# A change to a kernel

A Trainium2 kernel in raw Bass. Each change is traced through the code before it is run; then its result is given, and at the end why.

## The inputs

From the reference program:

~~~python
kernel_name = 'mk_gnn_preln_d2_gnn_r16_6123b6'
~~~

The reference program's inputs, by name, type and shape:

~~~text
x: float32 [3125, 256]
src: int32 [100000]
dst: int32 [100000]
edge_weight: float32 [100000]
L0_gnn_W1: float32 [256, 256]
L0_gnn_b1: float32 [256]
L0_gnn_g1: float32 [256]
L0_gnn_be1: float32 [256]
L0_gnn_W2: float32 [256, 256]
L0_gnn_b2: float32 [256]
L0_gnn_g2: float32 [256]
L0_gnn_be2: float32 [256]
L0_gnn_Wp: float32 [256, 256]
L0_gnn_bp: float32 [256]
L1_gnn_W1: float32 [256, 512]
L1_gnn_attn_l1: float32 [8, 64]
L1_gnn_attn_r1: float32 [8, 64]
L1_gnn_W2: float32 [512, 256]
L1_gnn_attn_l2: float32 [1, 256]
L1_gnn_attn_r2: float32 [1, 256]
~~~

## The kernel

This version passes the check below. Parts that the changes do not touch are left out, as marked.

~~~python
from contextlib import ExitStack
import concourse.bass as bass
from concourse import mybir
F32 = mybir.dt.float32
I32 = mybir.dt.int32
BF16 = mybir.dt.bfloat16
ALU = mybir.AluOpType
ACT = mybir.ActivationFunctionType
AX = mybir.AxisListType.X
P = 128
N = 3125
NB = 25
NP = NB * P
LAST = N - (NB - 1) * P
E = 100000
CH = 256
NC = 391
EP = NC * CH
J = EP // P
EFULL = (P - 1) * J
NS = E // CH + NB
D = 256
BIG = 1.0e30
EPS = 1e-5
class Eng:
    def __init__(self, sem):
        self.sem, self.n, self.q, self.seen = sem, 0, [], {}
    def need(self, *toks):
        for t in toks:
            if t is None:
                continue
            sem, v = t
            if self.seen.get(id(sem), 0) < v:
                self.seen[id(sem)] = v
                self.q.append(lambda e, sem=sem, v=v: e.wait_ge(sem, v))
    def do(self, f, *toks):
        self.need(*toks)
        self.n += 1
        self.q.append(lambda e: f(e).then_inc(self.sem, 1))
        return self.sem, self.n
    def raw(self, f, *toks):
        self.need(*toks)
        self.q.append(f)
    def replay(self, e):
        for f in self.q:
            f(e)
class Landing:
    def __init__(self, sem):
        self.sem, self.n = sem, 0
    def go(self, eng, f, *toks):
        eng.need(*toks)
        self.n += 16
        eng.q.append(lambda e: f(e).then_inc(self.sem, 16))
        return self.sem, self.n
def program(nc, x, src, dst, ew, w1, b1, g1, be1, w2, b2, g2, be2, wp, bp,
            gw1, al1, ar1, gw2, al2, ar2, out):
    ctx = ExitStack()
    with ctx:
        def sb(name, shape, dt=F32):
            return ctx.enter_context(nc.sbuf_tensor(name, shape, dt))
        def psum(name, shape):
            return ctx.enter_context(nc.psum_tensor(name, shape, F32))
        def sem(name):
            return ctx.enter_context(nc.semaphore(name))
        def dram(name, shape, dt=F32):
            return nc.dram_tensor(name, shape, dt).ap()
        V, T, A, G, S = (Eng(sem(f"s_{n}")) for n in "vtags")
        lands = {}
        def land(name):
            if name not in lands:
                lands[name] = Landing(sem(f"l_{name}"))
            return lands[name]
        t0 = dram("t0", [NP, D])
        t1 = dram("t1", [NP, D])
        t2 = dram("t2", [NP, 2 * D])
        t3 = dram("t3", [NP, D])
        el_d = dram("el_d", [NP, 8])
        el2_d = dram("el2_d", [NP, 1])
        h_d = dram("h_d", [EP, 8])
        h2_d = dram("h2_d", [EP, 1])
        ex_d = dram("ex_d", [NC, P, 16])
        ex2_d = dram("ex2_d", [NC, P, 2])
        es_d = dram("es_d", [NC, CH], I32)
        ed_d = dram("ed_d", [NC, CH], I32)
        edp_d = dram("edp_d", [EP + 2], I32)
        ewt_d = dram("ewt_d", [NC, CH])
        a0 = sb("a0", [P, 13000])
        a1 = sb("a1", [P, NB, D])
        xres = sb("xres", [P, NB, D])
        a3 = sb("a3", [P, 6400])
        src_n = sb("src_n", [P, J], I32)
        dst_n = sb("dst_n", [P, J], I32)
        w_n = a3[:, 1000:1000 + J]
        nh = sb("nh", [P, J])
        negh = sb("negh", [P, J])
        negt = sb("negt", [P, J])
        dl = sb("dl", [P, 2, 512])
        ndl = sb("ndl", [P, 2, 512])
        wsl = sb("wsl", [P, 2, 512])
        srci = sb("srci", [P, 2, 512], I32)
        br = sb("br", [4, P], I32)
        cr = sb("cr", [4, P], I32)
        w1s = sb("w1s", [P, 2, D])
        w2s = sb("w2s", [P, 2, D])
# ... lines 105 to 108 left out
        att1 = sb("att1", [P, 2, 512])
        att2 = sb("att2", [P, 2, D])
        iota = sb("iota", [P, P])
        iotab = sb("iotab", [P, P], BF16)
        ident = sb("ident", [P, P])
        ones = sb("ones", [P, P])
        upper = sb("upper", [P, P])
        ioc = sb("ioc", [P, 32])
        sio = sb("sio", [P, 4])
        small = sb("small", [P, 512])
        smalli = sb("smalli", [P, 64], I32)
        ends = sb("ends", [1, 2], I32)
        oh = sb("oh", [P, 4, 2, P])
        oht = sb("oht", [P, 2, P])
        exb = sb("exb", [P, 8, 16])
        yt = sb("yt", [P, 2, 512])
        stat = sb("stat", [P, NB, 6])
        mv = sb("mv", [P, NB, 2])
        rstd = sb("rstd", [P, NB])
        nmr = sb("nmr", [P, NB])
        elr = sb("elr", [P, NB, 16])
        den = sb("den", [P, NB, 8])
        sidx = sb("sidx", [P, NB], I32)
        deg = sb("deg", [P, NB])
        acol = sb("acol", [P, 4])
        ct = sb("ct", [8, 2, P + 1])
        cin = sb("cin", [P, 8])
        big0, big1 = psum("big0", [P, 1024]), psum("big1", [P, 1024])
        pbig = [big0, big1]
        tp = [psum("tp0", [P, 512]), psum("tp1", [P, 512])]
        mp = [psum("mp0", [P, 512]), psum("mp1", [P, 512])]
        def bc(ap, shape):
            return ap.to_broadcast(shape)
        c_i = G.do(lambda e: e.iota(iota[:, :], [[1, P]], base=0, channel_multiplier=0, allow_small_or_imprecise_dtypes=True))
        c_ib = G.do(lambda e: e.iota(iotab[:, :], [[1, P]], base=0, channel_multiplier=0, allow_small_or_imprecise_dtypes=True))
        c_ic = G.do(lambda e: e.iota(ioc[:, :], [[1, 32]], base=0, channel_multiplier=0, allow_small_or_imprecise_dtypes=True))
        c_s = G.do(lambda e: e.iota(sio[:, :], [[P, 4]], base=0, channel_multiplier=1, allow_small_or_imprecise_dtypes=True))
        c_z = G.do(lambda e: e.memset(ident[:, :], 0.0))
        c_id = G.do(lambda e: e.affine_select(out=ident[:, :], in_=ident[:, :], compare_op=ALU.not_equal, fill=1.0, base=0,
                                              pattern=[[-1, P]], channel_multiplier=1), c_z)
        c_on = G.do(lambda e: e.memset(ones[:, :], 1.0))
        c_zu = G.do(lambda e: e.memset(upper[:, :], 0.0))
        c_up = G.do(lambda e: e.affine_select(out=upper[:, :], in_=upper[:, :], compare_op=ALU.is_ge, fill=1.0, base=0,
                                              pattern=[[-1, P]], channel_multiplier=1), c_zu)
        ce = G.do(lambda e: e.memset(ends[:, 0:1], -1))
        ce = G.do(lambda e: e.memset(ends[:, 1:2], 5000), ce)
        m1 = V.do(lambda e: e.memset(dst_n[:, :], 4000))
        m2 = V.do(lambda e: e.memset(src_n[:, :], 0))
        m3 = V.do(lambda e: e.memset(w_n, 0.0))
        m4 = V.do(lambda e: e.memset(xres[:, NB - 1, :], 0.0))
        def nat(t, d, name, dep):
            lt = None
            for lo, p0, pn in ((0, 0, P - 1), (EFULL, P - 1, 1)):
                n = J if pn > 1 else E - EFULL
                lt = land(name).go(S, lambda e, lo=lo, p0=p0, pn=pn, n=n: e.dma_start(
                    t[p0:p0 + pn, 0:n], d[lo:lo + pn * n].rearrange("(p n) -> p n", n=n)), dep)
            return lt
        d_dst = nat(dst_n, dst, "dst", m1)
        half = 12
        d_x = land("x").go(S, lambda e: e.dma_start(xres[:, 0:half, :], x[0:half * P, :].rearrange("(b p) n -> p b n", p=P)))
        d_src = nat(src_n, src, "src", m2)
        d_w = nat(w_n, ew, "w", m3)
        land("x").go(S, lambda e: e.dma_start(xres[:, half:NB - 1, :], x[half * P:(NB - 1) * P, :].rearrange("(b p) n -> p b n", p=P)))
# ... lines 172 to 189 left out
        cnt = small[:, 0:NB]
# ... lines 191 to 213 left out
        for i, (name, d, dep) in enumerate((("rs", es_d, d_es), ("rd", ed_d, d_ed), ("rw", ewt_d, d_ew))):
# ... lines 215 to 231 left out
        for f, dep, tab in ((rsf, v_rs, srci), (rdf, v_rd, dl), (a0[:, 2048:3072], rows["rw"], wsl)):
# ... lines 233 to 242 left out
        for i, (q, tab) in enumerate(((bs, br), (cs, cr))):
            t = T.do(lambda e, q=q, i=i: e.transpose(banks[i][0:4, 0:P], q, ident[:, :]), v_tab)
            v_reg = V.do(lambda e, i=i, tab=tab: e.tensor_copy(tab[:, :], banks[i][0:4, 0:P]), t)
        def stats(b, ap, *deps):
            s = V.do(lambda e: e.bn_stats(stat[:, b, :], ap), *deps)
            return V.do(lambda e: e.bn_aggr(mv[:, b, :], stat[:, b, :]), s)
        def scales(dep):
            s = V.do(lambda e: e.tensor_scalar(nmr[:, :], mv[:, :, 1], EPS, None, ALU.add), dep)
            s = A.do(lambda e: e.activation(rstd[:, :], nmr[:, :], ACT.Sqrt), s)
            s = V.do(lambda e: e.reciprocal(rstd[:, :], rstd[:, :]), s)
            s = V.do(lambda e: e.tensor_tensor(nmr[:, :], mv[:, :, 0], rstd[:, :], ALU.mult), s)
            return V.do(lambda e: e.tensor_scalar(nmr[:, :], nmr[:, :], -1.0, None, ALU.mult), s)
        def norm(b, o, i, func, *deps):
            return A.do(lambda e: e.activation(o, i, func, bias=nmr[:, b:b + 1], scale=rstd[:, b:b + 1]), *deps)
        GRP = 5
        def store(t, name, b, tok):
            if b % GRP == GRP - 1:
                return land(name).go(S, lambda e: e.dma_start(
                    t[(b - GRP + 1) * P:(b + 1) * P, :].rearrange("(b p) n -> p b n", p=P), a1[:, b - GRP + 1:b + 1, :]), tok)
            return None
        for b in range(NB):
            v = stats(b, xres[:, b, :], d_x)
        v = scales(v)
        for b in range(NB):
            a = norm(b, a1[:, b, :], xres[:, b, :], ACT.Relu, v)
            tab_ready = store(t0, "t0", b, a) or None
        NR = 6
        ring_free = [None] * 8
        oh_free = [None] * 4
        ps_free = [None, None]
        ex_free = [None] * 8
        regs = {}
        def block_of(e, s):
            if s % 4 == 0:
                if "b" not in regs:
                    regs["b"] = [e.alloc_register(f"rb{i}") for i in range(4)]
                k = s // P
                e.load(regs["b"], br[k:k + 1, s % P:s % P + 4])
            return e.snap(regs["b"][s % 4], min_val=0, max_val=NB - 1)
        def chunk_of(e, s):
            if s % 4 == 0:
                if "c" not in regs:
                    regs["c"] = [e.alloc_register(f"rc{i}") for i in range(4)]
                k = s // P
                e.load(regs["c"], cr[k:k + 1, s % P:s % P + 4])
            return e.snap(regs["c"][s % 4], min_val=0, max_val=NC - 1)
        def aggregate(name, table, mode, acc, start, side=None):
            F = 512 if mode == "heads" else 256
            W = {"weights": 256, "heads": 520, "one": 257}[mode]
            nr = NR
            exd = {"heads": ex_d, "one": ex2_d}.get(mode)
            ew_ = 16 if mode == "heads" else 2
            pend = None
            done = start
            for s in range(NS):
                r = s % nr
                buf = [a3[:, (2 * r + k) * 512:(2 * r + k) * 512 + F] for k in range(2)]
                if exd is not None:
                    q = s % 8
                    x_in = land(f"ex{q}").go(S, lambda e, s=s, q=q: e.dma_start(
                        exb[:, q, 0:ew_], exd[bass.ds(chunk_of(e, s), 1), :, :].rearrange("o p f -> (o p) f")), ex_free[q], start, v_reg)
                for k in range(2):
                    g_in = land(f"g{r}").go(G, lambda e, s=s, k=k, buf=buf: e.indirect_dma_start(
                        out=buf[k], out_offset=None, in_=table,
                        in_offset=bass.IndirectOffsetOnAxis(ap=srci[:, k, s:s + 1], axis=0)), ring_free[r], start, v_tab)
                so = s % 4
                oks = []
                for k in range(2):
                    o = oh[:, so, k, :]
                    if mode == "heads":
                        a = A.do(lambda e, s=s, k=k: e.activation(oht[:, k, :], iota[:, :], ACT.Abs, bias=ndl[:, k, s:s + 1]),
                                 v_ndl, c_i, oh_free[so])
                        ok = A.do(lambda e, k=k, o=o: e.activation(o, oht[:, k, :], ACT.Relu, bias=1.0, scale=-1.0), a)
                    else:
                        sc = wsl[:, k, s:s + 1] if mode == "weights" else exb[:, s % 8, k:k + 1]
                        ok = V.do(lambda e, s=s, k=k, o=o, sc=sc: e.tensor_scalar(o, iota[:, :], dl[:, k, s:s + 1], sc, ALU.is_equal, ALU.mult),
                                  v_tab, c_i, oh_free[so], x_in if exd is not None else None)
                    oks.append(ok)
                if mode == "heads":
                    for k in range(2):
                        bv = buf[k].rearrange("p (h d) -> p h d", h=8)
                        mk = V.do(lambda e, k=k, bv=bv, s=s: e.tensor_tensor(
                            bv, bv, bc(exb[:, s % 8, 8 * k:8 * k + 8].rearrange("p (h o) -> p h o", o=1), [P, 8, 64]), ALU.mult), g_in, x_in)
                        oks.append(mk)
                if pend is not None:
                    done = pend()
                pp = pbig[s % 2]
                t = None
                for k in range(2):
                    t = T.do(lambda e, pp=pp, so=so, k=k, buf=buf: e.matmul(pp[:, 0:F], oh[:, so, k, :], buf[k], start=(k == 0), stop=(k == 1)),
                             *oks, g_in, ps_free[s % 2])
                if mode != "weights":
                    for k in range(2):
                        rhs = exb[:, s % 8, 8 * k:8 * k + 8] if mode == "heads" else ones[:, 0:1]
                        off = 512 if mode == "heads" else 256
                        t = T.do(lambda e, pp=pp, so=so, k=k, rhs=rhs, off=off: e.matmul(
                            pp[:, 512:512 + W - off], oh[:, so, k, :], rhs, start=(k == 0), stop=(k == 1)), x_in)
                ring_free[r] = t
                oh_free[so] = t
                if exd is not None:
                    ex_free[s % 8] = t
                def evac(s=s, t=t, pp=pp):
                    def add(e):
                        b = block_of(e, s)
                        d = acc[:, bass.ds(b * W, W)]
                        if mode == "one":
                            d = acc[:, bass.ds(b * W, 256)]
                            return e.tensor_tensor(d, d, pp[:, 0:256], ALU.add)
                        return e.tensor_tensor(d, d, pp[:, 0:W], ALU.add)
                    tok = V.do(add, t, done, v_reg)
                    if mode == "one":
                        def add2(e):
                            b = e.snap(regs["b"][s % 4], min_val=0, max_val=NB - 1)
                            d = acc[:, bass.ds(b * W + 256, 1)]
                            return e.tensor_tensor(d, d, pp[:, 512:513], ALU.add)
                        tok = V.do(add2)
                    ps_free[s % 2] = tok
                    return tok
                pend = evac
                if side is not None:
                    side(s)
            return pend()
        dn = [0]
        tfree, mfree, yfree = [None, None], [None, None], [None, None]
        def dense(inp, K, ws, Nc, dep, extra=0):
            i = dn[0] % 2
            dn[0] += 1
            for k in range(K):
                t = T.do(lambda e, k=k: e.transpose(tp[i][:, P * k:P * (k + 1)], inp[:, P * k:P * (k + 1)], ident[:, :]),
                         dep, c_id, tfree[i])
            c = A.do(lambda e: e.activation(yt[:, i, 0:P * K], tp[i][:, 0:P * K], ACT.Copy), t, yfree[i])
            tfree[i] = c
            for k in range(K):
                t = T.do(lambda e, k=k: e.matmul(mp[i][:, 0:Nc], yt[:, i, P * k:P * (k + 1)], ws[:, k, 0:Nc],
                                                 start=(k == 0), stop=(k == K - 1)), c, d_wt, mfree[i])
            if extra:
                for k in range(K):
                    t = T.do(lambda e, k=k: e.matmul(pbig[i][:, 0:extra], yt[:, i, P * k:P * (k + 1)], ws[:, k, Nc:Nc + extra],
                                                     start=(k == 0), stop=(k == K - 1)))
            yfree[i] = t
            return i, t
        a1f = a1[:, :, :].rearrange("p b n -> p (b n)")
        hb = a0[:, 6400:12800].rearrange("p (b n) -> p b n", n=D)
        lo = a0[:, 0:J]
        hi = a0[:, 800:800 + J]
        dti = a0[:, 1600:1600 + J].bitcast(I32)
        ohl = a0[:, 2400:2400 + 2 * 1024].bitcast(BF16).rearrange("p (u j d) -> p u j d", u=2, j=16)
        ohh = a0[:, 5000:5000 + 2 * 256].bitcast(BF16).rearrange("p (u j d) -> p u j d", u=2, j=16)
        hst = {"free": [None, None], "t": None}
        def bits():
            v = V.do(lambda e: e.tensor_scalar(dti, dst_n[:, :], 127, None, ALU.bitwise_and), v_reg)
            v = V.do(lambda e: e.tensor_copy(lo, dti), v)
            v = V.do(lambda e: e.tensor_scalar(dti, dst_n[:, :], 7, None, ALU.arith_shift_right), v)
            hst["v"] = V.do(lambda e: e.tensor_copy(hi, dti), v)
# ... lines 397 to 412 left out
        d_t0 = land("t0").sem, land("t0").n
        tok = aggregate("l0", t0, "weights", a1f, d_t0, histogram)
# ... lines 415 to 424 left out
        tfree[0] = tfree[1] = mfree[0] = v_sidx
        def conv_dense(tok, ws, ib, last):
            for b in range(NB):
                i, t = dense(a1[:, b, :], 2, ws, D, tok)
                v = V.do(lambda e, i=i, b=b: e.tensor_tensor(hb[:, b, :], mp[i][:, 0:D], vec[:, ib, :], ALU.add), t)
                mfree[i] = v
                v = stats(b, hb[:, b, :], v)
            v = scales(v)
            toks = []
            for b in range(NB):
                a = norm(b, hb[:, b, :], hb[:, b, :], ACT.Identity, v)
                g = V.do(lambda e, b=b: e.tensor_tensor(hb[:, b, :], hb[:, b, :], vec[:, ib + 1, :], ALU.mult), a)
                toks.append(V.do(lambda e, b=b: e.tensor_tensor(hb[:, b, :], hb[:, b, :], vec[:, ib + 2, :], ALU.add), g))
            outs = []
            for b in range(NB):
                outs.append(A.do(lambda e, b=b: e.activation(a1[:, b, :], hb[:, b, :], ACT.Gelu), toks[b]))
                if last is not None:
                    store(last, "t1", b, outs[-1])
            return outs
        conv_dense(tok, w1s, 0, t1)
        d_t1 = land("t1").sem, land("t1").n
        dpn = a0[:, 0:J].bitcast(I32)
        dnn = a0[:, 800:800 + J].bitcast(I32)
        def flags():
            land("dp").go(S, lambda e: e.dma_start(dpn, edp_d[0:EP].rearrange("(p n) -> p n", n=J)), d_edp, tok)
            l = land("dp").go(S, lambda e: e.dma_start(dnn, edp_d[2:EP + 2].rearrange("(p n) -> p n", n=J)), d_edp, tok)
            V.do(lambda e: e.tensor_tensor(nh[:, :], dst_n[:, :], dpn, ALU.is_equal), l)
            v = V.do(lambda e: e.tensor_tensor(negt[:, :], dst_n[:, :], dnn, ALU.is_equal))
            V.do(lambda e: e.tensor_scalar(negh[:, :], nh[:, :], BIG, -BIG, ALU.mult, ALU.add), v)
            v = V.do(lambda e: e.tensor_scalar(negt[:, :], negt[:, :], BIG, -BIG, ALU.mult, ALU.add), v)
            for i, q in enumerate((nh, negh, negt)):
                v2 = V.do(lambda e, i=i, q=q: e.tensor_reduce(acol[:, i:i + 1], q[:, :], AX, ALU.min), v)
            return v2
        v_fl = flags()
        z = V.do(lambda e: e.memset(a3[:, :], 0.0), tok)
        land("hz").go(S, lambda e: e.dma_start(h_d.rearrange("e h -> (e h)").rearrange("(p n) -> p n", p=P), a3[:, 0:J * 8]), z)
        d_hz = land("hz").go(S, lambda e: e.dma_start(h2_d.rearrange("e h -> (e h)").rearrange("(p n) -> p n", p=P), a3[:, 0:J]), z)
        ring_free[0:NR] = [d_hz] * NR
        f = v_fl
        for k in range(2):
            for i in range(2):
                f = V.do(lambda e, k=k, i=i: e.tensor_tensor(a0[:, 2000:2512], gw1s[:, k, 0:512], att1[:, i, :], ALU.mult), d_wt, f)
                f = V.do(lambda e, k=k, i=i: e.tensor_reduce(gw1s[:, k, 512 + 8 * i:520 + 8 * i],
                                                             a0[:, 2000:2512].rearrange("p (h d) -> p h d", h=8), AX, ALU.add), f)
        for k in range(4):
            for i in range(2):
                f = V.do(lambda e, k=k, i=i: e.tensor_tensor(a0[:, 2000:2256], gw2s[:, k, 0:D], att2[:, i, :], ALU.mult), f)
                f = V.do(lambda e, k=k, i=i: e.tensor_reduce(gw2s[:, k, D + i:D + i + 1], a0[:, 2000:2256], AX, ALU.add), f)
        v_fold = f
        tok = aggregate("l1", t1, "weights", a1f, d_t1)
        outs = conv_dense(tok, w2s, 3, None)
        for b in range(NB):
            i, t = dense(a1[:, b, :], 2, wps, D, outs[b])
            v = V.do(lambda e, i=i, b=b: e.tensor_tensor(hb[:, b, :], mp[i][:, 0:D], vec[:, 6, :], ALU.add), t)
            mfree[i] = v
            v = V.do(lambda e, b=b: e.tensor_tensor(xres[:, b, :], xres[:, b, :], hb[:, b, :], ALU.add), v)
            v = stats(b, xres[:, b, :], v)
        v = scales(v)
        stage = a3[:, 0:2048].rearrange("p (u n) -> p u n", n=512)
        sfree = [None] * 4
        for b in range(NB):
            a = norm(b, a1[:, b, :], xres[:, b, :], ACT.Relu, v)
            i, t = dense(a1[:, b, :], 2, gw1s, 512, a, 16)
            T.need(v_fold)
            u = b % 4
            c = V.do(lambda e, i=i, u=u: e.tensor_copy(stage[:, u, :], mp[i][:, :]), t, sfree[u])
            c = V.do(lambda e, i=i, b=b: e.tensor_copy(elr[:, b, :], pbig[i][:, 0:16]))
            mfree[i] = c
            sfree[u] = land(f"st{u}").go(S, lambda e, b=b, u=u: e.dma_start(t2[b * P:(b + 1) * P, :], stage[:, u, :]), c)
        d_el = land("el").go(S, lambda e: e.dma_start(el_d.rearrange("(b p) h -> p b h", p=P), elr[:, :, 0:8]), c)
        t2_ready = list(sfree)
        for u in range(4):
            ring_free[u] = sfree[u]
        def carry(lcol, acolumn, H, op0, op1, init, back, dep):
            t = T.do(lambda e: e.transpose(tp[0][0:H, 0:P], lcol, ident[:, :]), dep)
            t = T.do(lambda e: e.transpose(tp[1][0:H, 0:P], bc(acolumn, [P, H]), ident[:, :]), v_fl)
            v = V.do(lambda e: e.tensor_copy(ct[0:H, 0, 0:P], tp[1][0:H, 0:P]), t)
            v = V.do(lambda e: e.memset(ct[0:H, 1, :], init), v)
            if not back:
                v = V.do(lambda e: e.tensor_tensor_scan(ct[0:H, 1, 1:P + 1], ct[0:H, 0, 0:P], tp[0][0:H, 0:P], init, op0, op1), v)
                c = ct[0:H, 1, 0:P]
            else:
                v = V.do(lambda e: e.tensor_tensor_scan(ct[0:H, 1, 0:P][:, ::-1], ct[0:H, 0, 0:P][:, ::-1],
                                                        tp[0][0:H, 0:P][:, ::-1], init, op0, op1), v)
                c = ct[0:H, 1, 1:P + 1]
            t = T.do(lambda e: e.transpose(tp[0][:, 256:256 + H], c, ident[0:H, 0:H]), v)
            return V.do(lambda e: e.tensor_copy(cin[:, 0:H], tp[0][:, 256:256 + H]), t)
        def scan(H, o, i, f, ac, op0, op1, init, back, dep):
            st = -1 if back else 1
            v = dep
            for first in (True, False):
                for h in range(H):
                    ini = init if first else cin[:, h:h + 1]
                    vv = V.do(lambda e, h=h, ini=ini: e.tensor_tensor_scan(
                        o[:, :, h][:, ::st], f[:, ::st], i[:, :, h][:, ::st], ini, op0, op1), v)
                v = vv
                if first:
                    edge = 0 if back else J - 1
                    v = carry(o[:, edge, :], ac, H, op0, op1, init, back, v)
            return v
        def attention(H, eld, elsem, er_sb, hd, exd_flat, dep):
            elv = a0[:, 0:J * H].rearrange("p (j h) -> p j h", h=H)
            erv = a0[:, 6400:6400 + J * H].rearrange("p (j h) -> p j h", h=H)
            fv = a1f[:, 0:J * H].rearrange("p (j h) -> p j h", h=H)
            mvv = a3[:, 0:J * H].rearrange("p (j h) -> p j h", h=H)
            flat = [q for q in (a0[:, 0:J * H], a0[:, 6400:6400 + J * H], a1f[:, 0:J * H], a3[:, 0:J * H])]
            for b in range(NB):
                d = land(f"sc{H}").go(G, lambda e, b=b: e.indirect_dma_start(
                    out=hd, out_offset=bass.IndirectOffsetOnAxis(ap=sidx[:, b:b + 1], axis=0), in_=er_sb(b), in_offset=None,
                    bounds_check=EP - 1, oob_is_err=False), dep, v_sidx, d_hz)
            l = land(f"hl{H}").go(S, lambda e: e.dma_start(flat[1], hd.rearrange("e h -> (e h)").rearrange("(p n) -> p n", p=P)), d)
            for j in range(J):
                g = land(f"eg{H}").go(G, lambda e, j=j: e.indirect_dma_start(
                    out=elv[:, j, :], out_offset=None, in_=eld,
                    in_offset=bass.IndirectOffsetOnAxis(ap=src_n[:, j:j + 1], axis=0)), elsem)
            v = scan(H, mvv, erv, nh, acol[:, 0:1], ALU.mult, ALU.add, 0.0, False, l)
            v = scan(H, fv, elv, negh, acol[:, 1:2], ALU.add, ALU.max, -BIG, False, (V.need(g), v)[1])
            v = scan(H, erv, fv, negt, acol[:, 2:3], ALU.add, ALU.max, -BIG, True, v)
            v = V.do(lambda e: e.tensor_tensor(flat[1], flat[1], flat[3], ALU.add), v)
            v = V.do(lambda e: e.scalar_tensor_tensor(out=flat[1], in0=flat[1], scalar=0.2, in1=flat[1], op0=ALU.mult, op1=ALU.max), v)
            v = V.do(lambda e: e.tensor_tensor(flat[0], flat[0], flat[3], ALU.add), v)
            v = V.do(lambda e: e.scalar_tensor_tensor(out=flat[0], in0=flat[0], scalar=0.2, in1=flat[0], op0=ALU.mult, op1=ALU.max), v)
            v = V.do(lambda e: e.tensor_tensor(flat[0], flat[0], flat[1], ALU.subtract), v)
            a = A.do(lambda e: e.activation(flat[2], flat[0], ACT.Exp), v)
            return land(f"exs{H}").go(S, lambda e: e.dma_start(exd_flat, flat[2]), a), a
        d_ex, a = attention(8, el_d, d_el, lambda b: elr[:, b, 8:16], h_d,
                            ex_d.rearrange("c p f -> (c p f)").rearrange("(p n) -> p n", p=P), c)
        acc1 = a0[:, :]
        z = V.do(lambda e: e.memset(acc1, 0.0), a)
        G.need(a, *t2_ready)
        for i in range(2):
            ps_free[i] = mfree[i]
        tok = aggregate("g1", t2, "heads", acc1, d_ex)
        a13 = acc1.rearrange("p (b w) -> p b w", w=520)
        rden = a1f[:, 0:200].rearrange("p (b h) -> p b h", h=8)
        v = V.do(lambda e: e.tensor_scalar(den[:, :, :], a13[:, :, 512:520], 1e-30, None, ALU.max), tok)
        v = V.do(lambda e: e.reciprocal(den[:, :, :], den[:, :, :]), v)
        t3_st = a1
        etmp = a3[:, 0:4096].rearrange("p (u n) -> p u n", n=512)
        v0 = v
        for b in range(NB):
            u = 2 * (b % 4)
            blk = a13[:, b, 0:512].rearrange("p (h d) -> p h d", h=8)
            v = V.do(lambda e, b=b, blk=blk: e.tensor_tensor(blk, blk, bc(den[:, b, :].rearrange("p (h o) -> p h o", o=1), [P, 8, 64]), ALU.mult), v0)
            v = V.do(lambda e, b=b, u=u: e.tensor_scalar(etmp[:, u, :], a13[:, b, 0:512], 0.0, None, ALU.min), v)
            a = A.do(lambda e, u=u: e.activation(etmp[:, u + 1, :], etmp[:, u, :], ACT.Exp), v)
            v = V.do(lambda e, b=b: e.tensor_scalar(a13[:, b, 0:512], a13[:, b, 0:512], 0.0, -1.0, ALU.max, ALU.add), v)
            v = V.do(lambda e, b=b, u=u: e.tensor_tensor(a13[:, b, 0:512], a13[:, b, 0:512], etmp[:, u + 1, :], ALU.add), a, v)
            i, t = dense(a13[:, b, 0:512], 4, gw2s, D, v, 2)
            c = V.do(lambda e, i=i, b=b: e.tensor_copy(a1[:, b, :], mp[i][:, 0:D]), t)
            c = V.do(lambda e, i=i, b=b: e.tensor_copy(elr[:, b, 0:2], pbig[i][:, 0:2]))
            mfree[i] = c
            store(t3, "t3", b, c)
        d_t3 = land("t3").sem, land("t3").n
        d_el2 = land("el2").go(S, lambda e: e.dma_start(el2_d.rearrange("(b p) h -> p b h", p=P), elr[:, :, 0:1], allow_slow_non_contiguous=True), c)
        V.need(d_t3)
        G.need(c)
        d_ex2, a = attention(1, el2_d, d_el2, lambda b: elr[:, b, 1:2], h2_d,
                             ex2_d.rearrange("c p f -> (c p f)").rearrange("(p n) -> p n", p=P), c)
        acc2 = a0[:, 0:NB * 257]
        z = V.do(lambda e: e.memset(acc2, 0.0), a)
        G.need(a)
        for i in range(2):
            ps_free[i] = mfree[i]
        S.need(d_t3)
        G.need(d_t3)
        tok = aggregate("g2", t3, "one", acc2, d_ex2)
        a23 = acc2.rearrange("p (b w) -> p b w", w=257)
        v = V.do(lambda e: e.tensor_scalar(deg[:, :], a23[:, :, 256], 1e-30, None, ALU.max), tok)
        v = V.do(lambda e: e.reciprocal(deg[:, :], deg[:, :]), v)
        v0 = v
        for b in range(NB):
            v = V.do(lambda e, b=b: e.scalar_tensor_tensor(out=a1[:, b, :], in0=a23[:, b, 0:D], scalar=deg[:, b:b + 1], in1=xres[:, b, :],
                                                           op0=ALU.mult, op1=ALU.add), v0)
            if b < NB - 1 and b % 6 == 5:
                land("out").go(S, lambda e, b=b: e.dma_start(out[(b - 5) * P:(b + 1) * P, :].rearrange("(b p) n -> p b n", p=P),
                                                             a1[:, b - 5:b + 1, :]), v)
        fin = land("out").go(S, lambda e: e.dma_start(out[(NB - 1) * P:N, :], a1[0:LAST, NB - 1, :]), v)
        S.need(fin)
        block = ctx.enter_context(nc.Block())
        @block.sync
        def _(e):
            S.replay(e)
        @block.gpsimd
        def _(e):
            G.replay(e)
        @block.scalar
        def _(e):
            A.replay(e)
        @block.vector
        def _(e):
            V.replay(e)
        @block.tensor
        def _(e):
            T.replay(e)
_INS = ["x", "src", "dst", "edge_weight", "L0_gnn_W1", "L0_gnn_b1", "L0_gnn_g1", "L0_gnn_be1", "L0_gnn_W2", "L0_gnn_b2",
        "L0_gnn_g2", "L0_gnn_be2", "L0_gnn_Wp", "L0_gnn_bp", "L1_gnn_W1", "L1_gnn_attn_l1", "L1_gnn_attn_r1", "L1_gnn_W2",
        "L1_gnn_attn_l2", "L1_gnn_attn_r2"]
_OUTS = [((N, D), "float32")]
def kernel(**inputs):
# ... lines 625 to 630 left out
    for name in _INS:
        a = _np.ascontiguousarray(inputs[name])
        arrays[f"in_{name}_dram"] = a
        args.append(nc.dram_tensor(f"in_{name}_dram", a.shape, _mybir.dt.from_np(a.dtype), kind="ExternalInput").ap())
    for i, (shape, dtype) in enumerate(_OUTS):
        dt = _mybir.dt.from_np(_np.dtype(dtype))
        args.append(nc.dram_tensor(f"out_{i}_dram", shape, dt, kind="ExternalOutput").ap())
# ... lines 638 to 642 left out
~~~

## The check

Each version is built for the chip and then run in the instruction-level simulator with its race detector on. The run must end, and the outputs must be finite and agree with the reference within bounds. A version can fail by a data race, a semaphore race, a deadlock, NaN or inf, wrong values, a read of memory that it has not written, or a refusal by the build. The simulator fills memory that was never written with NaN and refuses most reads of bytes that still belong to an earlier tile.

## Change 1, to the kernel above

~~~diff
--- before.py
+++ after.py
@@ -19,6 +19,7 @@
 J = EP // P
 EFULL = (P - 1) * J
 NS = E // CH + NB
+NG = (J + 15) // 16
 D = 256
 BIG = 1.0e30
 EPS = 1e-5
@@ -84,6 +85,9 @@
         ed_d = dram("ed_d", [NC, CH], I32)
         edp_d = dram("edp_d", [EP + 2], I32)
         ewt_d = dram("ewt_d", [NC, CH])
+        trlo_d = dram("trlo_d", [J, P], BF16)
+        ot_d = dram("ot_d", [P, J * P], BF16)
+        hm_d = dram("hm_d", [P, J * NB], BF16)
         a0 = sb("a0", [P, 13000])
         a1 = sb("a1", [P, NB, D])
         xres = sb("xres", [P, NB, D])
@@ -115,6 +119,7 @@
         upper = sb("upper", [P, P])
         ioc = sb("ioc", [P, 32])
         sio = sb("sio", [P, 4])
+        pidx = sb("pidx", [P, 1])
         small = sb("small", [P, 512])
         smalli = sb("smalli", [P, 64], I32)
         ends = sb("ends", [1, 2], I32)
@@ -133,16 +138,17 @@
         acol = sb("acol", [P, 4])
         ct = sb("ct", [8, 2, P + 1])
         cin = sb("cin", [P, 8])
-        big0, big1 = psum("big0", [P, 1024]), psum("big1", [P, 1024])
-        pbig = [big0, big1]
-        tp = [psum("tp0", [P, 512]), psum("tp1", [P, 512])]
-        mp = [psum("mp0", [P, 512]), psum("mp1", [P, 512])]
+        ps = psum("ps", [P, 8 * 512])
+        pbig = [ps[:, 1024 * i:1024 * (i + 1)] for i in range(3)]
+        tp = [ps[:, 512 * i:512 * (i + 1)] for i in (4, 5)]
+        mp = [ps[:, 512 * i:512 * (i + 1)] for i in (6, 7)]
         def bc(ap, shape):
             return ap.to_broadcast(shape)
         c_i = G.do(lambda e: e.iota(iota[:, :], [[1, P]], base=0, channel_multiplier=0, allow_small_or_imprecise_dtypes=True))
         c_ib = G.do(lambda e: e.iota(iotab[:, :], [[1, P]], base=0, channel_multiplier=0, allow_small_or_imprecise_dtypes=True))
         c_ic = G.do(lambda e: e.iota(ioc[:, :], [[1, 32]], base=0, channel_multiplier=0, allow_small_or_imprecise_dtypes=True))
         c_s = G.do(lambda e: e.iota(sio[:, :], [[P, 4]], base=0, channel_multiplier=1, allow_small_or_imprecise_dtypes=True))
+        c_pi = G.do(lambda e: e.iota(pidx[:, :], [[1, 1]], base=0, channel_multiplier=1, allow_small_or_imprecise_dtypes=True))
         c_z = G.do(lambda e: e.memset(ident[:, :], 0.0))
         c_id = G.do(lambda e: e.affine_select(out=ident[:, :], in_=ident[:, :], compare_op=ALU.not_equal, fill=1.0, base=0,
                                               pattern=[[-1, P]], channel_multiplier=1), c_z)
@@ -265,11 +271,11 @@
         v = scales(v)
         for b in range(NB):
             a = norm(b, a1[:, b, :], xres[:, b, :], ACT.Relu, v)
-            tab_ready = store(t0, "t0", b, a) or None
+            store(t0, "t0", b, a)
         NR = 6
         ring_free = [None] * 8
         oh_free = [None] * 4
-        ps_free = [None, None]
+        ps_free = [None] * 3
         ex_free = [None] * 8
         regs = {}
         def block_of(e, s):
@@ -292,7 +298,7 @@
             nr = NR
             exd = {"heads": ex_d, "one": ex2_d}.get(mode)
             ew_ = 16 if mode == "heads" else 2
-            pend = None
+            pend = []
             done = start
             for s in range(NS):
                 r = s % nr
@@ -324,13 +330,13 @@
                         mk = V.do(lambda e, k=k, bv=bv, s=s: e.tensor_tensor(
                             bv, bv, bc(exb[:, s % 8, 8 * k:8 * k + 8].rearrange("p (h o) -> p h o", o=1), [P, 8, 64]), ALU.mult), g_in, x_in)
                         oks.append(mk)
-                if pend is not None:
-                    done = pend()
-                pp = pbig[s % 2]
+                if len(pend) == 2:
+                    done = pend.pop(0)()
+                pp = pbig[s % 3]
                 t = None
                 for k in range(2):
                     t = T.do(lambda e, pp=pp, so=so, k=k, buf=buf: e.matmul(pp[:, 0:F], oh[:, so, k, :], buf[k], start=(k == 0), stop=(k == 1)),
-                             *oks, g_in, ps_free[s % 2])
+                             *oks, g_in, ps_free[s % 3])
                 if mode != "weights":
                     for k in range(2):
                         rhs = exb[:, s % 8, 8 * k:8 * k + 8] if mode == "heads" else ones[:, 0:1]
@@ -356,12 +362,14 @@
                             d = acc[:, bass.ds(b * W + 256, 1)]
                             return e.tensor_tensor(d, d, pp[:, 512:513], ALU.add)
                         tok = V.do(add2)
-                    ps_free[s % 2] = tok
+                    ps_free[s % 3] = tok
                     return tok
-                pend = evac
+                pend.append(evac)
                 if side is not None:
                     side(s)
-            return pend()
+            for f in pend:
+                done = f()
+            return done
         dn = [0]
         tfree, mfree, yfree = [None, None], [None, None], [None, None]
         def dense(inp, K, ws, Nc, dep, extra=0):
@@ -471,7 +479,44 @@
                 f = V.do(lambda e, k=k, i=i: e.tensor_tensor(a0[:, 2000:2256], gw2s[:, k, 0:D], att2[:, i, :], ALU.mult), f)
                 f = V.do(lambda e, k=k, i=i: e.tensor_reduce(gw2s[:, k, D + i:D + i + 1], a0[:, 2000:2256], AX, ALU.add), f)
         v_fold = f
-        tok = aggregate("l1", t1, "weights", a1f, d_t1)
+        slo = a0[:, 4000:4000 + J]
+        shi = a0[:, 4800:4800 + J]
+        sti = a0[:, 5600:5600 + J].bitcast(I32)
+        trb = a0[:, 2600:2600 + 448].bitcast(BF16).rearrange("p (g e) -> p g e", e=P)
+        v = V.do(lambda e: e.tensor_scalar(sti, src_n[:, :], 127, None, ALU.bitwise_and), v_fold)
+        v = V.do(lambda e: e.tensor_copy(slo, sti), v)
+        v = V.do(lambda e: e.tensor_scalar(sti, src_n[:, :], 7, None, ALU.arith_shift_right), v)
+        v_shi = V.do(lambda e: e.tensor_copy(shi, sti), v)
+        v = v_shi
+        for g in range(7):
+            n = min(P, J - P * g)
+            t = T.do(lambda e, g=g, n=n: e.transpose(tp[g // 4][0:n, P * (g % 4):P * (g % 4 + 1)], slo[:, P * g:P * g + n], ident[:, :]), v)
+        for g in range(7):
+            n = min(P, J - P * g)
+            v = V.do(lambda e, g=g, n=n: e.tensor_copy(trb[0:n, g, :], tp[g // 4][0:n, P * (g % 4):P * (g % 4 + 1)]), t)
+        d_tr = land("tr").go(S, lambda e: e.dma_start(trlo_d[0:6 * P, :].rearrange("(g j) e -> j g e", j=P), trb[:, 0:6, :]), v)
+        d_tr = land("tr").go(S, lambda e: e.dma_start(trlo_d[6 * P:J, :], trb[0:J - 6 * P, 6, :]), v)
+        tfree[0] = tfree[1] = ps_free[2] = v
+        obb = a0[:, 6400:8448].bitcast(BF16).rearrange("p (u n) -> p u n", u=2)
+        obo = a0[:, 8448:10496].bitcast(BF16).rearrange("p (u n) -> p u n", u=2)
+        obh = a0[:, 10496:10896].bitcast(BF16).rearrange("p (u j d) -> p u j d", u=2, d=NB)
+        otf = {"b": [None, None], "o": [None, None]}
+        def one_hots(s):
+            if s % 8 != 4 or s // 8 >= NG:
+                return
+            g = s // 8
+            jn = min(16, J - 16 * g)
+            u = g % 2
+            l = land(f"ob{u}").go(S, lambda e: e.dma_start(obb[:, u, 0:jn * P], trlo_d[16 * g:16 * g + jn, :].rearrange("j e -> (j e)").rearrange(
+                "(o n) -> o n", o=1).to_broadcast([P, jn * P])), d_tr, otf["b"][u])
+            v = V.do(lambda e: e.tensor_scalar(obo[:, u, 0:jn * P], obb[:, u, 0:jn * P], pidx[:, :], None, ALU.is_equal), l, c_pi, otf["o"][u])
+            otf["b"][u] = v
+            v = V.do(lambda e: e.tensor_tensor(obh[:, u, 0:jn, :], bc(iotab[:, 0:NB].rearrange("p (o d) -> p o d", o=1), [P, jn, NB]),
+                                               bc(shi[:, 16 * g:16 * g + jn].rearrange("p (j o) -> p j o", o=1), [P, jn, NB]), ALU.is_equal), v_shi)
+            land(f"oo{u}").go(S, lambda e: e.dma_start(ot_d[:, 2048 * g:2048 * g + jn * P], obo[:, u, 0:jn * P]), v)
+            otf["o"][u] = land(f"oo{u}").go(S, lambda e: e.dma_start(hm_d[:, 400 * g:400 * g + jn * NB], obh[:, u, 0:jn, :].rearrange("p j d -> p (j d)")), v)
+        tok = aggregate("l1", t1, "weights", a1f, d_t1, one_hots)
+        S.need(*otf["o"])
         outs = conv_dense(tok, w2s, 3, None)
         for b in range(NB):
             i, t = dense(a1[:, b, :], 2, wps, D, outs[b])
@@ -495,6 +540,9 @@
         t2_ready = list(sfree)
         for u in range(4):
             ring_free[u] = sfree[u]
+        V.need(*sfree)
+        S.need(*sfree)
+        t2_land = c
         def carry(lcol, acolumn, H, op0, op1, init, back, dep):
             t = T.do(lambda e: e.transpose(tp[0][0:H, 0:P], lcol, ident[:, :]), dep)
             t = T.do(lambda e: e.transpose(tp[1][0:H, 0:P], bc(acolumn, [P, H]), ident[:, :]), v_fl)
@@ -522,7 +570,51 @@
                     edge = 0 if back else J - 1
                     v = carry(o[:, edge, :], ac, H, op0, op1, init, back, v)
             return v
-        def attention(H, eld, elsem, er_sb, hd, exd_flat, dep):
+        tbl = sb("tbl", [P, 3, 200], BF16)
+        def lookup(H, elv, el_sb, groups, dep):
+            el = el_sb.rearrange("p b h -> p h b")
+            W = H * NB
+            tv = [tbl[:, i, 0:W].rearrange("p (h b) -> p h b", h=H) for i in range(3)]
+            r = a1f[:, 0:W].rearrange("p (h b) -> p h b", h=H)
+            v = V.do(lambda e: e.tensor_copy(tv[0], el), dep)
+            v = V.do(lambda e: e.tensor_tensor(r, el, tv[0], ALU.subtract), v)
+            v = V.do(lambda e: e.tensor_copy(tv[1], r), v)
+            v = V.do(lambda e: e.tensor_tensor(r, r, tv[1], ALU.subtract), v)
+            v_t = V.do(lambda e: e.tensor_copy(tv[2], r), v)
+            NU = 4
+            ot = a3[:, 0:1024 * NU].bitcast(BF16).rearrange("p (u n) -> p u n", u=NU)
+            hm = a3[:, 1024 * NU:1224 * NU].bitcast(BF16).rearrange("p (u j d) -> p u j d", u=NU, d=NB)
+            tmp = a1f[:, 400:400 + 1600].rearrange("p (u n) -> p u n", u=2)
+            per, stride = (4, 256) if H == 8 else (16, 32)
+            tf, of, pf = [v_t, v_t], [dep] * NU, [v_t] * 3
+            cnt = [0]
+            def part(g, u, q, m, l):
+                b, c = cnt[0] % 3, cnt[0] % 2
+                cnt[0] += 1
+                pp = pbig[b][:, 0:per * stride].rearrange("p (t w) -> p t w", w=stride)
+                for i in range(m):
+                    for k in range(3):
+                        t = T.do(lambda e, i=i, k=k: e.matmul(pp[:, i, 0:W], ot[:, u, (q + i) * P:(q + i + 1) * P], tbl[:, k, 0:W],
+                                                              start=(k == 0), stop=(k == 2)), l, v_t, pf[b])
+                tv4 = tmp[:, c, 0:m * W].rearrange("p (t h d) -> p t h d", t=m, d=NB)
+                v = V.do(lambda e: e.tensor_tensor(tv4, pp[:, 0:m, 0:W].rearrange("p t (h d) -> p t h d", d=NB),
+                                                   bc(hm[:, u, q:q + m, :].rearrange("p t (o d) -> p t o d", o=1), [P, m, H, NB]),
+                                                   ALU.mult), t, l, tf[c])
+                pf[b] = of[u] = v
+                j0 = 16 * g + q
+                tf[c] = V.do(lambda e: e.tensor_reduce(elv[:, j0:j0 + m, :].rearrange("p t h -> p (t h)"),
+                                                       tmp[:, c, 0:m * W].rearrange("p (x d) -> p x d", d=NB), AX, ALU.add), v)
+            def group(g):
+                jn = min(16, J - 16 * g)
+                u = g % NU
+                land(f"ot{u}").go(S, lambda e: e.dma_start(ot[:, u, 0:jn * P], ot_d[:, 2048 * g:2048 * g + jn * P]), of[u])
+                l = land(f"ot{u}").go(S, lambda e: e.dma_start(hm[:, u, 0:jn, :].rearrange("p j d -> p (j d)"), hm_d[:, 400 * g:400 * g + jn * NB]))
+                for q in range(0, jn, per):
+                    part(g, u, q, min(per, jn - q), l)
+            for g in range(groups):
+                group(g)
+            return tf[0], tf[1]
+        def attention(H, eld, elsem, el_sb, er_sb, hd, exd_flat, dep, groups, look):
             elv = a0[:, 0:J * H].rearrange("p (j h) -> p j h", h=H)
             erv = a0[:, 6400:6400 + J * H].rearrange("p (j h) -> p j h", h=H)
             fv = a1f[:, 0:J * H].rearrange("p (j h) -> p j h", h=H)
@@ -533,11 +625,14 @@
                     out=hd, out_offset=bass.IndirectOffsetOnAxis(ap=sidx[:, b:b + 1], axis=0), in_=er_sb(b), in_offset=None,
                     bounds_check=EP - 1, oob_is_err=False), dep, v_sidx, d_hz)
             l = land(f"hl{H}").go(S, lambda e: e.dma_start(flat[1], hd.rearrange("e h -> (e h)").rearrange("(p n) -> p n", p=P)), d)
-            for j in range(J):
+            toks = lookup(H, elv, el_sb, groups, look)
+            g = None
+            for j in range(16 * groups, J):
                 g = land(f"eg{H}").go(G, lambda e, j=j: e.indirect_dma_start(
                     out=elv[:, j, :], out_offset=None, in_=eld,
                     in_offset=bass.IndirectOffsetOnAxis(ap=src_n[:, j:j + 1], axis=0)), elsem)
-            v = scan(H, mvv, erv, nh, acol[:, 0:1], ALU.mult, ALU.add, 0.0, False, l)
+            V.need(*toks, l)
+            v = scan(H, mvv, erv, nh, acol[:, 0:1], ALU.mult, ALU.add, 0.0, False, toks[0])
             v = scan(H, fv, elv, negh, acol[:, 1:2], ALU.add, ALU.max, -BIG, False, (V.need(g), v)[1])
             v = scan(H, erv, fv, negt, acol[:, 2:3], ALU.add, ALU.max, -BIG, True, v)
             v = V.do(lambda e: e.tensor_tensor(flat[1], flat[1], flat[3], ALU.add), v)
@@ -547,19 +642,17 @@
             v = V.do(lambda e: e.tensor_tensor(flat[0], flat[0], flat[1], ALU.subtract), v)
             a = A.do(lambda e: e.activation(flat[2], flat[0], ACT.Exp), v)
             return land(f"exs{H}").go(S, lambda e: e.dma_start(exd_flat, flat[2]), a), a
-        d_ex, a = attention(8, el_d, d_el, lambda b: elr[:, b, 8:16], h_d,
-                            ex_d.rearrange("c p f -> (c p f)").rearrange("(p n) -> p n", p=P), c)
+        S.need(c)
+        d_ex, a = attention(8, el_d, d_el, elr[:, :, 0:8], lambda b: elr[:, b, 8:16], h_d,
+                            ex_d.rearrange("c p f -> (c p f)").rearrange("(p n) -> p n", p=P), c, 35, t2_land)
         acc1 = a0[:, :]
         z = V.do(lambda e: e.memset(acc1, 0.0), a)
         G.need(a, *t2_ready)
-        for i in range(2):
-            ps_free[i] = mfree[i]
+        ps_free[:] = [mfree[0], mfree[1], None]
         tok = aggregate("g1", t2, "heads", acc1, d_ex)
         a13 = acc1.rearrange("p (b w) -> p b w", w=520)
-        rden = a1f[:, 0:200].rearrange("p (b h) -> p b h", h=8)
         v = V.do(lambda e: e.tensor_scalar(den[:, :, :], a13[:, :, 512:520], 1e-30, None, ALU.max), tok)
         v = V.do(lambda e: e.reciprocal(den[:, :, :], den[:, :, :]), v)
-        t3_st = a1
         etmp = a3[:, 0:4096].rearrange("p (u n) -> p u n", n=512)
         v0 = v
         for b in range(NB):
@@ -579,13 +672,12 @@
         d_el2 = land("el2").go(S, lambda e: e.dma_start(el2_d.rearrange("(b p) h -> p b h", p=P), elr[:, :, 0:1], allow_slow_non_contiguous=True), c)
         V.need(d_t3)
         G.need(c)
-        d_ex2, a = attention(1, el2_d, d_el2, lambda b: elr[:, b, 1:2], h2_d,
-                             ex2_d.rearrange("c p f -> (c p f)").rearrange("(p n) -> p n", p=P), c)
+        d_ex2, a = attention(1, el2_d, d_el2, elr[:, :, 0:1], lambda b: elr[:, b, 1:2], h2_d,
+                             ex2_d.rearrange("c p f -> (c p f)").rearrange("(p n) -> p n", p=P), c, NG, d_t3)
         acc2 = a0[:, 0:NB * 257]
         z = V.do(lambda e: e.memset(acc2, 0.0), a)
         G.need(a)
-        for i in range(2):
-            ps_free[i] = mfree[i]
+        ps_free[:] = [mfree[0], mfree[1], None]
         S.need(d_t3)
         G.need(d_t3)
         tok = aggregate("g2", t3, "one", acc2, d_ex2)
~~~

### Trace

1. The diff in order.
 - Constants and DRAM: NG = 49 (J = 782); new DRAM tensors trlo_d, ot_d, hm_d.
 - SBUF and PSUM: new SBUF pidx. One PSUM tensor `ps` of 8 banks: pbig = banks 0-1, 2-3, 4-5; tp = 4, 5; mp = 6, 7.
 - aggregate: evacuation becomes two deep over three accumulators; ps_free has three entries.
 - Before l1: slo, shi, sti and trb in a0, seven transposes, land "tr". Side function one_hots: obb, obo, obh in a0, lands ob{u} and oo{u}, then `S.need(*otf["o"])`.
 - After the t2 stores: V and S wait on sfree. New lookup with tbl, ot/hm in a3, tmp in a1f, lands ot{u}.
 - attention: the gathers start at 16*groups; groups is 35 for H=8 and 49 for H=1.

2. Does the memory fit? PSUM is 4096*4 = 16 KiB, all eight banks, the same total as before. For SBUF, with omitted weights sized from their use (wps 2048, gw1s 4224, gw2s 4128, vec of 7 rows 7168), the old total is about 208824 bytes. tbl adds 1200 and pidx 4, giving 210028 against about 212,800. It fits, with the sizes on the omitted lines inferred.

3. Three accumulators: can T overwrite an unevacuated one?
 - At s=0 and s=1 nothing is popped. At s=2, evac(0) is popped and sets ps_free[0].
 - At s=3, evac(1) is popped and T uses pbig[0] with ps_free[0] = evac(0).
 - At s=414, evac(412) is popped and pbig[0] needs evac(411), which was set at s=413. The final loop drains 413 and 414.
 - block_of loads registers at s%4==0, and the evacuations keep their order, so the register values match. No cycle: evac(s-2) needs t(s-2), already queued ahead of T's step s.

4. pbig[2] aliases tp. In l0 the printed code cannot show which bank histogram accumulates into, since those lines are left out. The visible `tfree[0] = tfree[1] = mfree[0] = v_sidx` does not settle it. In l1, ps_free[2] = v follows the copies out of tp. Afterwards, dense transposes wait on `tok`, the last evacuation. In g1, T waits for mk on V, and V comes after the last carry copy from tp. In g2 the `ok` token does the same. These orderings hold.

5. The transposed indices. Six full blocks and one of 14 give 782. trb needs 7*128 bf16 = 448 fp32 words, as allotted. slo is 4000-4782, shi 4800-5582, sti 5600-6382, disjoint from trb at 2600-3048. Thus trlo_d[j,e] = slo[e,j]. Both "tr" DMAs are counted to 32 before any obb load.

6. one_hots, g=0 at s=4, u=0: obb[:,0] is loaded, V writes obo[:,0] and obh[:,0], and S starts two stores on oo0, to 32. At g=1, s=12, u=1. At g=2, s=20, `otf["o"][u]` makes V wait for oo0 >= 32 before rewriting slot 0. At g=48, s=388, jn=14: ot_d ends at 98304+1792 = 100096 and hm_d at 19200+350 = 19550, both exact. Each wait on a landing asks for the full count issued so far, and after that wait comes the landing's next load or pair of stores, so no semaphore race appears.

7. Is the first reuse of hb's bytes by obb/obo ordered after the l0 Gelu reads? S waits on outs[24] through store(t1), and V waits on "dp", which S issued afterwards. This closes both writers.

8. What happens to obo and obh after l1? obo is a0[8448:10496] and obh is a0[10496:10896]. hb is a0[6400:12800], so obo is hb blocks 8 to 15, and obh lies in blocks 16 and 17. conv_dense writes them with `V.do(... tensor_tensor(hb[:, b, :], mp[i][:, 0:D], ...), t)`. The last readers are the oo1 stores of g=47 and the oo0 stores of g=48. The only later wait printed is `S.need(*otf["o"])`, on S. V's last waits are g=47 on g=45's stores and g=48 on g=46's.

9. Is there an indirect order? From s=389 to 414, mode "weights" has no x_in, so S issues nothing that V awaits. V waits for T; T waits for g_in from G; G waits for T through ring_free. dense waits for tok, d_wt, c and mfree, none of which comes after the oo DMAs. conv_dense is called with last=None, so S takes no part. No path leads from completion of g=48's two oo0 stores to V's write. The Trainium skill's DMA page makes the completion semaphore the proof that a transfer is done; V never waits on it. The gap of some 26 steps makes an actual overlap unlikely in time, but gives no ordering. This is a write-after-read hazard.

10. Does the earlier code carry a similar pair? Its stage stores read a3[0:2048] and V's first scan wrote a3 without waiting on sfree. There V did wait on "hl", a later DMA of the same S queue. A detector that credits that queue order would accept it; here V awaits no S DMA issued after g=48's stores, so that credit would not help them. A detector judging only by time would accept both.

11. lookup values: ot[p,j*P+e] = (slo[e,j]==p), so a matmul row e yields tbl at its low index, and hm selects the block. Three bf16 terms retain the fp32 value closely. H=8 uses stride 256, two results per bank; H=1 uses stride 32 over one bank. Each start/stop triple finishes before the next start, and per the Trainium skill's PSUM page a start clears bits, not data, so finished results survive.

12. lookup ordering: each ot{u} pair waits for of[u], V's last use, which waited for T. pbig reuse waits for pf[b]. a3 is guarded by sfree at H=8 and by d_t3 at H=1. DRAM reads of ot_d and hm_d follow S.need on both oo totals. For H=1, range(784, 782) is empty, g is None, and need skips it. elv is completely written by 48*16+14 = 782 columns.

13. The three-free-dimension APs and PSUM reads on V are ordinary; V has one PSUM input in the product. pidx is an fp32 [P,1] scalar written by G, awaited by c_pi.

14. Weighing: values, bounds, slots and counts trace correctly. The sole fault found is V's rewrite in hb blocks 8-17 with the last oo0 stores unawaited. It is met before the lookup phase. The forecast is a data race on a0 between the one-hot store and the w2s conv_dense addition, with a moderate chance that the detector lets a pair so distant in time go.

Verdict before the run: it fails with a data race (chance of passing: 40 in 100).

### Result

The version failed with a data race.

~~~text
RaceCondition: Single-core race (core 0)
WRITE(a0) without proper synchronization with prior op READ(a0) that updates l_oo0 to 784, but this WRITE only waited on l_oo0 >= 768. The prior op is SDMA packets on HWDGE queue of SP (qSPDynamicHW) engines 0,1,2,3,4,5,6,7,8,9,10,11,12,13,14,15 (#192 on engine 0).
Prior Instruction I-316 :  SP DMACopy wait:S[s_v]>=2897 out=[dt.bfloat16@ot_d_set+98304:[[100096, 128], [1, 1792]]] in=[dt.bfloat16@a0_set+16896:[[26000, 128], [1, 1792]]] queue=qSPDynamicHW mode=Copy oob_is_err=True cce_op=AluOpType.bypass single_packet=False ant_dge_precooked=True  update:S[l_oo0]+=16
Current Instruction I-35285 : DVE TensorTensor wait:S[s_t]>=2614 out=[dt.float32@a0_set+8448:[[13000, 128], [1, 256]]] in=[dt.float32@ps_set+3584:[[4096, 128], [1, 256]], dt.float32@vec_set+768:[[1792, 128], [1, 256]]] op=AluOpType.add  update:S[s_v]++1
~~~

## Trying a fix

Steps 8 and 9 found this. The l_oo0 update to 784 is g=48's ot_d store; the DVE add at a0 column 8448 had waited only on 768, g=46's pair. V is to wait for the full totals, 800 and 768, before conv_dense.

~~~diff
--- before.py
+++ after.py
@@ -518,4 +518,5 @@
         tok = aggregate("l1", t1, "weights", a1f, d_t1, one_hots)
         S.need(*otf["o"])
+        V.need(*otf["o"])
         outs = conv_dense(tok, w2s, 3, None)
         for b in range(NB):
~~~

V now waits for the last pair on each oo landing before any hb addition, so blocks 8 to 17 are rewritten after the stores have read them; the later A writes follow V. S issues those stores without needing later V work, so no cycle arises. No space or count changes. The lookup phase has not yet been confirmed, and the left-out histogram could share a bank with pbig[2]; its traced waits make passing likely. Chance of passing: 82 in 100.

The patched version passed the check.

The message names slot 0's last `ot_d` store; by the code the `hm_d` store of the same pair lacked V's wait as well. The patch adds the waits for both totals and cures the fault; the patched version was not run on a chip. The wait stands ahead of all of `conv_dense`, so it also holds back the additions into `hb` blocks 0 to 7, which those stores do not read. By the code, a wait just before b = 8 would be enough. The forecast's shared bank for `histogram` guessed at left-out lines; the run shows no failure there.

## Why change 1 failed

The deciding rule builds on the Trainium skill's DMA page, where only the full completion count, not a part of it, means that a DMA's data has landed: the engine that rewrites a DMA's source must be ordered after the DMA's reads, which a wait for that count ensures. Before the change no printed DMA read the bytes of `hb`, so waits among V, A and T protected them in `conv_dense`. The chip lacks the order too; some 26 aggregate steps separate the pair, which is distance in time and not an order.

The trace in hindsight. Steps 8 and 9 hold for the stores of g=48 and decided it. The SBUF sum in step 2 rests on omitted tensors sized from their use; the 1792 row of `vec` in the message supports seven rows. Step 4 left `histogram` open, and the pass of the patched version shows no failure there. Step 10 left open how queue order is treated: within one ring a later packet's write does come after an earlier packet's read, but nothing is ordered across engines, and V awaited no such later DMA after g=48's stores. The result settles the doubt that a pair so far apart might be let go. The trace named no second fault, and the run of the patched version showed none.

To carry over. When a side task stages DMA sources in scratch that a later phase reuses, check that the engine writing there next is ordered after the reads of the last store of every slot, by its own wait or through another engine or a later DMA that it awaits. The ring's own reuse waits stop one round short, and a wait on the issuing queue does not hold back another engine unless that engine awaits something issued after it.
